# Rework of the last tile's edge sums and its normalisation tail on the PE and the vector engine

A Trainium2 kernel in raw Bass, reviewed for correctness before it was run.

## The reference

~~~python
import numpy as np
import jax
import jax.numpy as jnp
def _softmax(x, axis=-1):
    return jax.nn.softmax(x, axis=axis)
def _gelu(x):
    return jax.nn.gelu(x, approximate=True)
def _silu(x):
    return jax.nn.silu(x)
def _sigmoid(x):
    return jax.nn.sigmoid(x)
def _layernorm(x, axis=-1, eps=1e-05):
    m = jnp.mean(x, axis=axis, keepdims=True)
    v = jnp.var(x, axis=axis, keepdims=True)
    return (x - m) / jnp.sqrt(v + eps)
def _scatter_add(tgt, idx, src, axis=0):
    return tgt.at[idx].add(src)
def _segment_sum(src, seg, n):
    return jax.ops.segment_sum(src, seg, n)
kernel_name = 'mk_adj_resnorm_d1_adj_r2_b0c785'
def setup_inputs(seed: int=0):
    np.random.seed(seed)
    _w = jnp.asarray
    def _rec_inputs():
        import jax
        import jax.numpy as jnp
        _gk = jax.random.key(seed)
        x = -0.0005207 + 1.001 * jax.random.normal(jax.random.fold_in(_gk, 1), (4096, 128), jnp.float32)
        _a = jax.random.bernoulli(jax.random.fold_in(_gk, 2), 0.00390625, (4096, 4096))
        _a = jnp.logical_or(_a, jnp.swapaxes(_a, -1, -2))
        _a = jnp.logical_or(_a, jnp.eye(4096, dtype=bool))
        adj = _a.astype(jnp.int32)
        return (x, adj)
    x, adj = _rec_inputs()
    def _L0_gnn_setup():
        import jax, jax.numpy as jnp
        import numpy as np
        N = 4096
        IN_CH = 128
        HID = 128
        NEG_INF = -1000000000.0
        key = jax.random.key(seed)
        ks = jax.random.split(key, 7)
        inlayer = jax.random.normal(ks[0], (N, IN_CH), dtype=jnp.float32)
        adj_mat = jax.random.randint(ks[1], (N, N), 0, 2, dtype=jnp.int32)
        s0 = (6.0 / (IN_CH + HID)) ** 0.5
        s1 = (6.0 / (HID + 1)) ** 0.5
        W = jax.random.uniform(ks[2], (HID, IN_CH), jnp.float32, -s0, s0)
        w1 = jax.random.uniform(ks[3], (1, HID), jnp.float32, -s1, s1)
        b1 = jax.random.uniform(ks[4], (1,), jnp.float32, -s1, s1)
        w2 = jax.random.uniform(ks[5], (1, HID), jnp.float32, -s1, s1)
        b2 = jax.random.uniform(ks[6], (1,), jnp.float32, -s1, s1)
        return {'inlayer': inlayer, 'adj_mat': adj_mat, 'W': W, 'w1': w1, 'b1': b1, 'w2': w2, 'b2': b2}
    _L0_gnn_all = _L0_gnn_setup()
    _L0_gnn_in = {k: v for k, v in _L0_gnn_all.items() if k in ('W', 'w1', 'b1', 'w2', 'b2')}
    del _L0_gnn_all
    return {'x': x, 'adj': adj, 'L0_gnn_W': _L0_gnn_in['W'], 'L0_gnn_w1': _L0_gnn_in['w1'], 'L0_gnn_b1': _L0_gnn_in['b1'], 'L0_gnn_w2': _L0_gnn_in['w2'], 'L0_gnn_b2': _L0_gnn_in['b2']}
def reference(x, adj, L0_gnn_W, L0_gnn_w1, L0_gnn_b1, L0_gnn_w2, L0_gnn_b2):
    import jax
    import jax.numpy as jnp
    def _L0_gnn_ref(inlayer, adj_mat, W, w1, b1, w2, b2):
        import jax, jax.numpy as jnp
        import numpy as np
        N = 4096
        IN_CH = 128
        HID = 128
        NEG_INF = -1000000000.0
        in_fts = W @ inlayer.T
        f1 = (w1 @ in_fts).T + b1
        f2 = (w2 @ in_fts).T + b2
        logits = f1 + f2.T
        bias_mat = jnp.where(adj_mat > 0, 0.0, NEG_INF).astype(logits.dtype)
        coefs = jax.nn.softmax(jax.nn.leaky_relu(logits) + bias_mat, axis=-1)
        vals = coefs @ inlayer
        return vals
    x = _layernorm(x + _L0_gnn_ref(x, adj, L0_gnn_W, L0_gnn_w1, L0_gnn_b1, L0_gnn_w2, L0_gnn_b2), axis=-1)
    return x
_drawn_inputs = setup_inputs
def setup_inputs(seed=0):
    import zlib
    import numpy as np
    out = dict(_drawn_inputs(seed))
    spreads = {}
    factors = {}
    for name, (base, spread) in spreads.items():
        noise = np.random.default_rng([zlib.crc32(name.encode()), seed]).standard_normal(out[name].shape)
        drawn = base * np.exp(spread * noise) if base else spread * noise
        out[name] = jnp.asarray(drawn.astype(out[name].dtype))
    for name, factor in factors.items():
        out[name] = (out[name] * factor).astype(out[name].dtype)
    return out
~~~

## The kernel before

This version passed the check below.

Parts that the change does not touch are left out, as marked.

~~~python
from contextlib import ExitStack
import concourse.bass as bass
from concourse import mybir
ALU = mybir.AluOpType
ACT = mybir.ActivationFunctionType
F32 = mybir.dt.float32
F16 = mybir.dt.float16
BF16 = mybir.dt.bfloat16
FP8 = mybir.dt.float8e5
I32 = mybir.dt.int32
U32 = mybir.dt.uint32
I8 = mybir.dt.int8
AX_X = mybir.AxisListType.X
P = 128
SQ = 32
NEG_SLOPE = 0.01
NEG_INF = 1.0e9
EPS = 1.0e-5
SCALE = 64.0
LOW = 2048.0
TINY = 2.0 ** -60
F2_SPAN = 13.8
F_ABS = 31.0
X_MAX = 510.0
X_MIN = 0.25
EDGE = -68.0
MINUS = 0x3C3C3C3C
PLUS = 0x80808080
def gat_kernel(nc, x, adj, W, w1, b1, w2, b2, out):
    N, D = x.shape
    NT = N // P
    QT = 4
    NQ = NT // QT
    A = P // SQ
    JA = N // A
    NK = JA // SQ
    KB = 4
    NB = NK // KB
    G = P // SQ
    DV = D + 1
    BCH = 4
    CN = NK // BCH
    NXB = NK // KB
    TB = G * JA
# ... lines 45 to 50 left out
    with ExitStack() as ctx:
        def sb(name, shape, dt):
            return ctx.enter_context(nc.sbuf_tensor(name, shape, dt))
        def sem(name):
            return ctx.enter_context(nc.semaphore(name))
# ... lines 56 to 86 left out
        wrow = sb("wrow", [2, P], F32)
        f1s = sb("f1s", [P, A, NK], F32)
        alike = sb("alike", [P, P], F32)
        nf1l = sb("nf1l", [P, A * NK], F32)
        f1n = sb("f1n", [P, NT], F32)
        stat = sb("stat", [P, 4], F32)
        stmax = sb("stmax", [2, 2], F32)
        stdiag = sb("stdiag", [2, 4], F32)
        gst = sb("gst", [P, 4], F32)
        rng = sb("rng", [P, 4], F32)
        flag = sb("flag", [P, 1], I32)
        nF2 = sb("nF2", [P, 1], F32)
        be = sb("be", [P, NK], F32)
        de = sb("de", [P, NK], F32)
        cs = sb("cs", [P, 2, NK], F32)
        dlow = sb("dlow", [P, 2, NK], F32)
        gsum = sb("gsum", [P, NT], F32)
        mrow = sb("mrow", [P, NT], F32)
        ea = sb("ea", [P, 2, NT], F32)
        ac = sb("ac", [P, 2, NT], F32)
        xt8 = sb("xt8", [P, NB], F32)
        xt1 = sb("xt1", [P, 1], F32)
        xeps = sb("xeps", [P, DV], F32)
        ntot = sb("ntot", [P, QT, DV], F32)
        rec = sb("rec", [P, QT], F32)
        bns = sb("bns", [P, 2, QT, 6], F32)
        mv = sb("mv", [P, 2, QT, 2], F32)
        vpe = sb("vpe", [P, QT], F32)
        mhalf = sb("mhalf", [P, QT], F32)
        rstd = sb("rstd", [P, 2, QT], F32)
        nmr = sb("nmr", [P, 2, QT], F32)
        own = sb("own", [P, 4, QT], F32)
        rec_l, vpe_l, rstd_l, nmr_l = (own[:, i] for i in range(4))
        gnmax = sb("gnmax", [P, 1], F32)
        gden = sb("gden", [P, 1], F32)
        ps = ctx.enter_context(nc.psum_tensor("ps", [P, 8, 512], F32))
        STAT_BANK = (3, 7)
        FIRST = 2
        ORDER = (1, 0, 2, 3)
        w_in = sem("w_in")
        w12_in = sem("w12_in")
        brow_in = sem("brow_in")
        b12_made = sem("b12_made")
        b12_ready = sem("b12_ready")
        f2l_act = sem("f2l_act")
        gram_made = sem("gram_made")
        den_step = sem("den_step")
        xl_in = [sem(f"xl_in{i}") for i in range(BCH)]
        xn_in = sem("xn_in")
        nat_in = [sem(f"nat_in{i}") for i in range(QT)]
        ident_zero = sem("ident_zero")
        same_step = sem("same_step")
        consts_ready = sem("consts_ready")
        pick_ready = sem("pick_ready")
        v_made = sem("v_made")
        vsb_ready = sem("vsb_ready")
        xv_ready = sem("xv_ready")
        f2l_ready = sem("f2l_ready")
        f2b_ready = sem("f2b_ready")
        w12_made = sem("w12_made")
        w12_ready = sem("w12_ready")
        x_turned = sem("x_turned")
        xT_ready = sem("xT_ready")
        f1_made = sem("f1_made")
        f1s_ready = sem("f1s_ready")
        alike_ready = sem("alike_ready")
        nf1_made = sem("nf1_made")
        nf1l_ready = sem("nf1l_ready")
        f1n_ready = sem("f1n_ready")
        stat_ready = sem("stat_ready")
        stat_turned = sem("stat_turned")
        stmax_ready = sem("stmax_ready")
        diag_ready = sem("diag_ready")
        gst_made = sem("gst_made")
        gst_ready = sem("gst_ready")
        nF2_ready = sem("nF2_ready")
        rng_step = sem("rng_step")
        exp_ready = sem("exp_ready")
        cs_ready = [sem(f"cs_ready{m}") for m in range(2)]
        den_hi = [sem(f"den_hi{m}") for m in range(2)]
        den_ready = [sem(f"den_ready{m}") for m in range(2)]
        rows_ready = sem("rows_ready")
        row_step = sem("row_step")
        ea_ready = sem("ea_ready")
        y_act = sem("y_act")
        y1_act = sem("y1_act")
        y_ready = [sem(f"y_ready{m}") for m in range(2)]
        hi_ready = [sem(f"hi_ready{m}") for m in range(2)]
        table_ready = [sem(f"table_ready{m}") for m in range(2)]
        xt1_ready = sem("xt1_ready")
        xsum_made = sem("xsum_made")
        xeps_ready = sem("xeps_ready")
        sign_ready = sem("sign_ready")
        cast_done = sem("cast_done")
        comb_done = sem("comb_done")
        turn_done = sem("turn_done")
        plus_ready = sem("plus_ready")
        minus_made = sem("minus_made")
        sums_made = sem("sums_made")
        sums_out = sem("sums_out")
        sums_added = sem("sums_added")
        low_lifted = sem("low_lifted")
        total_ready = sem("total_ready")
        rec_ready = sem("rec_ready")
        y_done = sem("y_done")
        bn_step = sem("bn_step")
        mv_ready = sem("mv_ready")
        pool_step = sem("pool_step")
        rstd_ready = sem("rstd_ready")
        out_ready = sem("out_ready")
        last_step = sem("last_step")
        last_var_ready = sem("last_var_ready")
        last_rstd_ready = sem("last_rstd_ready")
        last_ready = sem("last_ready")
        last_scale_step = sem("last_scale_step")
        tile_ready = sem("tile_ready")
        last_stored = sem("last_stored")
        out_stored = sem("out_stored")
        end_stored = sem("end_stored")
        flag_ready = sem("flag_ready")
        g_adj_in = sem("g_adj_in")
        g_f2_made = sem("g_f2_made")
        g_f2_ready = sem("g_f2_ready")
        g_step = sem("g_step")
        g_max_ready = sem("g_max_ready")
        g_exp_ready = sem("g_exp_ready")
        g_turned = sem("g_turned")
        g_pt_ready = sem("g_pt_ready")
        g_sum_made = sem("g_sum_made")
        g_out_ready = sem("g_out_ready")
        g_rstd = sem("g_rstd")
        g_stored = sem("g_stored")
        steps_begun = {e.engine: sem(f"steps_begun_{n}") for n, e in
# ... lines 220 to 222 left out
        EARLY = 4
        AHEAD = 3
# ... lines 225 to 237 left out
        def store_end(eng, g):
            eng.dma_start(out_t[NT - 1, g], post[g * SQ:(g + 1) * SQ, 1, 0, QT - 1, 0:D]).then_inc(end_stored, 16)
        @block.sync
        def _(sp):
# ... lines 242 to 257 left out
            with sp.If(go):
# ... lines 259 to 264 left out
                with sp.Fori(2, NQ // 2) as turn:
                    load_quad(2 * turn)
                    load_quad(2 * turn + 1)
                sp.wait_ge(out_ready, NQ - 1)
                for g in range(G):
                    sp.dma_start(out_u[NQ // 2 - 1, g][:, 0:QT], ybt[g * SQ:(g + 1) * SQ, 0]).then_inc(last_stored, 16)
                for i, cs_done in enumerate(((0, 1), (2,))):
                    sp.wait_ge(last_ready, i + 1)
                    for c in cs_done:
                        sp.dma_start(out_t[NT - QT + c], post[:, 1, 0, c, 0:D]).then_inc(last_stored, 16)
                sp.wait_ge(out_stored, 16 * G * (NQ // 2 - 1))
                sp.wait_ge(last_stored, 16 * (G + QT - 1))
                sp.wait_ge(tile_ready, 1)
# ... lines 278 to 295 left out
        def _(pool):
# ... lines 297 to 312 left out
            for i, m in enumerate((1, 0)):
                pool.wait_ge(den_hi[m], 1)
                pool.tensor_scalar(dlow[:, m], btv[m][:, :, D], -LOW, None, ALU.mult).then_inc(den_step, 1)
                pool.wait_ge(den_step, i + 1)
                pool.wait_ge(cs_ready[m], 1)
                pool.tensor_tensor(btv[m][:, :, DV + D], dlow[:, m], cs[:, m, :], ALU.add).then_inc(den_ready[m], 1)
            def load_rows(h):
                for g in range(G):
                    pool.dma_start(xn[g * SQ:(g + 1) * SQ, h * NT // 2:(h + 1) * NT // 2, :],
                                   x_h[h, g]).then_inc(xn_in, 16)
            pool.wait_ge(gst_ready, 1)
            pool.tensor_tensor(rng[:, 0:1], gst[:, 0:1], gst[:, 1:2], ALU.add).then_inc(rng_step, 1)
            pool.tensor_scalar(rng[:, 1:2], gst[:, 0:1], gst[:, 1:2], None, ALU.max).then_inc(rng_step, 1)
            pool.wait_ge(rng_step, 2)
            pool.tensor_scalar(rng[:, 0:1], rng[:, 0:1], F2_SPAN, None, ALU.is_le).then_inc(rng_step, 1)
            pool.wait_ge(f1n_ready, G)
            pool.tensor_scalar(gsum[:, :], f1n[:, :], gst[:, 0:1], None, ALU.add).then_inc(row_step, 1)
            pool.tensor_scalar(ea[:, 1, :], f1n[:, :], NEG_SLOPE, None, ALU.mult).then_inc(row_step, 1)
            pool.wait_ge(row_step, 2)
            pool.tensor_scalar(mrow[:, :], gsum[:, :], 0.0, NEG_SLOPE, ALU.min, ALU.mult).then_inc(row_step, 1)
            pool.tensor_scalar(ea[:, 0, :], gsum[:, :], 0.0, None, ALU.max).then_inc(row_step, 1)
            pool.wait_ge(row_step, 4)
            pool.tensor_tensor(mrow[:, :], mrow[:, :], ea[:, 0, :], ALU.add).then_inc(row_step, 1)
            pool.wait_ge(row_step, 5)
            pool.tensor_tensor(ea[:, 0, :], gsum[:, :], mrow[:, :], ALU.subtract)
            pool.tensor_tensor(ea[:, 1, :], ea[:, 1, :], mrow[:, :], ALU.subtract).then_inc(ea_ready, 1)
            pool.wait_ge(gst_ready, 2)
            pool.tensor_scalar(rng[:, 2:3], gst[:, 2:3], rng[:, 1:2], F_ABS, ALU.add, ALU.is_le).then_inc(rng_step, 1)
            pool.tensor_scalar(rng[:, 3:4], gst[:, 3:4], (SCALE * X_MAX) ** 2, rng[:, 0:1], ALU.is_le,
                               ALU.mult).then_inc(rng_step, 1)
            pool.wait_ge(rng_step, 5)
            pool.tensor_scalar(rng[:, 1:2], gst[:, 3:4], (SCALE * X_MIN) ** 2 * N, rng[:, 2:3], ALU.is_ge,
                               ALU.mult).then_inc(rng_step, 1)
            pool.wait_ge(rng_step, 6)
            pool.tensor_scalar(flag[:, :], rng[:, 1:2], rng[:, 3:4], None, ALU.mult).then_inc(flag_ready, 1)
            pool.wait_ge(f1_made, 2)
            load_rows(0)
            go = fast(pool)
            with pool.If(go):
                def rows(q, s):
                    pool.wait_ge(mv_ready, q + 1)
                    apart(pool)
                    pool.tensor_scalar(nmr[:, s], mv[:, s, :, 0], -1.0, None, ALU.mult)
                    pool.tensor_scalar(vpe[:, :], mv[:, s, :, 1], EPS, None, ALU.add).then_inc(pool_step, 1)
                    pool.wait_ge(pool_step, 2 * q + 1)
                    pool.tensor_tensor(rstd[:, s], vpe[:, :], mhalf[:, :], ALU.pow).then_inc(pool_step, 1)
                    pool.wait_ge(pool_step, 2 * q + 2)
                    pool.tensor_tensor(nmr[:, s], nmr[:, s], rstd[:, s], ALU.mult).then_inc(rstd_ready, 1)
                def store(u):
                    pool.wait_ge(out_ready, 2 * u + 2)
# ... lines 363 to 371 left out
                for i, (c, w) in enumerate(((0, 2), (2, 1), (3, 1))):
                    pool.wait_ge(last_var_ready, i + 1)
                    pool.tensor_tensor(rstd_l[:, c:c + w], vpe_l[:, c:c + w], mhalf[:, 0:w],
                                       ALU.pow).then_inc(last_rstd_ready, 1)
                    if c < QT - 1:
                        pool.tensor_scalar(nmr_l[:, c:c + w], mv[:, 1, c:c + w, 0], -1.0, None,
                                           ALU.mult).then_inc(last_scale_step, 1)
                        pool.wait_ge(last_scale_step, 2 * i + 1)
                        pool.wait_ge(last_rstd_ready, i + 1)
                        pool.tensor_tensor(nmr_l[:, c:c + w], nmr_l[:, c:c + w], rstd_l[:, c:c + w],
                                           ALU.mult).then_inc(last_scale_step, 1)
            with pool.Else():
                load_rows(1)
                with pool.Fori(0, NT) as t:
                    pool.wait_ge(mv_ready, t + 1)
                    apart(pool)
                    pool.tensor_scalar(vpe[:, 0:1], mv[:, 0, 0, 1:2], EPS, None, ALU.add).then_inc(pool_step, 1)
                    pool.wait_ge(pool_step, t + 1)
                    pool.tensor_tensor(rstd[:, 0, 0:1], vpe[:, 0:1], mhalf[:, 0:1], ALU.pow).then_inc(g_rstd, 1)
            pool.nop()
        @block.scalar
        def _(act):
# ... lines 394 to 514 left out
            with act.If(go):
# ... lines 516 to 535 left out
                LEAD = 6
# ... lines 537 to 561 left out
                def evacuate_minus(c):
                    t = NT - QT + c
                    act.wait_ge(minus_made, t - EARLY + 1)
                    act.activation(post[:, 1, 1, c, :], ps[:, 2 * c + 1, 0:2 * DV], ACT.Copy,
                                   scale=ac[:, 1, t:t + 1]).then_inc(sums_out, 1)
                def normalise_last(i, c, w):
                    act.wait_ge(last_scale_step, 2 * (i + 1))
# ... lines 569 to 591 left out
        def _(dve):
            def f2_products(i, n0, n1, s0=None, between=None):
                w = n1 - n0
                s0 = n0 if s0 is None else s0
                dve.wait_ge(xl_in[n0 // CN], 16 * A)
                dve.tensor_tensor(xv.rearrange("p (n d) -> p n d", n=NK)[:, n0:n1, :],
                                  xl.rearrange("p (n d) -> p n d", n=NK)[:, n0:n1, :],
                                  vsb[:, None, 0:D].to_broadcast([P, w, D]), ALU.mult).then_inc(xv_ready, 1)
                if between:
                    between()
                dve.wait_ge(xv_ready, i + 1)
                dve.tensor_reduce(f2l[:, s0:n1], xv.rearrange("p (n d) -> p n d", n=NK)[:, s0:n1, :], AX_X,
                                  ALU.add).then_inc(f2l_ready, 1)
            def f2_rows():
                dve.transpose(f2b.rearrange("p (b r k) -> p b k r", r=SQ, k=KB),
                              f2l.rearrange("p (b k o) -> p b k o", k=KB, o=1).to_broadcast([P, NB, KB, SQ])
                              ).then_inc(f2b_ready, 1)
            def spread_f1(part, n0, n1, bank, at):
                w = n1 - n0
                dve.wait_ge(f1_made, part + 1)
                dve.scalar_tensor_tensor(out=f1s[:, :, n0:n1],
                                         in0=ps[:, bank, None, at:at + w].to_broadcast([P, A, w]),
                                         scalar=b12[:, 0:1],
                                         in1=same.rearrange("p (a s) -> p a s", a=A)[:, :, 0:1].to_broadcast([P, A, w]),
                                         op0=ALU.add, op1=ALU.mult).then_inc(f1s_ready, 1)
            def stat_max(j, c0, c1):
                w = c1 - c0
# ... lines 619 to 622 left out
                dve.tensor_scalar(stdiag[0:w, c0:c1], ident[0:w, 0:w], stmax[0:w, j:j + 1], None,
                                  ALU.mult).then_inc(diag_ready, 1)
            def stat_out(j, c0, c1):
                dve.wait_ge(gst_made, j + 1)
                dve.tensor_copy(gst[:, c0:c1], ps[:, STAT_BANK[j], 64 + c0:64 + c1]).then_inc(gst_ready, 1)
                dve.wait_ge(gst_ready, j + 1)
            def scale_x(m, h, i0=0):
                w = CN - i0
                dve.tensor_tensor(ybuf[:, h, i0:], xl_chunk(h)[:, i0:],
                                  cs[:, m, h * CN + i0:(h + 1) * CN, None].to_broadcast([P, w, D]),
                                  ALU.mult).then_inc(y_ready[m], 1)
            def low_x(m, h):
                part = slice(h * CN, (h + 1) * CN)
                dve.wait_ge(hi_ready[m], h + 1 if m else ORDER.index(h) + 1)
                dve.scalar_tensor_tensor(out=btv[m][:, part, DV:DV + D], in0=btv[m][:, part, 0:D], scalar=-LOW,
                                         in1=ybuf[:, h], op0=ALU.mult, op1=ALU.add).then_inc(table_ready[m], 1)
            def cast(t, c, q):
                dve.wait_ge(nat_in[c], 16 * A * (q + 1))
                dve.tensor_scalar(mn[:, c % 2], nat[:, c], 0, EDGE, ALU.is_gt, ALU.mult).then_inc(cast_done, 1)
            def combine(t, c):
                dve.wait_ge(cast_done, t + 1)
# ... lines 644 to 646 left out
            def turn(t, c):
                dve.wait_ge(comb_done, t + 1)
                if not (isinstance(t, int) and t < QT):
                    dve.wait_ge(sums_made, t - QT + 1)
                dve.transpose(turned[c].rearrange("p (b g s) -> p g b s", b=NB, g=G),
                              mn_w[c % 2].rearrange("p (g b r) -> p g b r", g=G, b=NB)).then_inc(turn_done, 1)
            def plus(t, c):
                dve.wait_ge(turn_done, t + 1)
                dve.tensor_scalar(plus_w[c], turned[c], PLUS, 1, ALU.bitwise_and,
                                  ALU.logical_shift_right).then_inc(plus_ready, 1)
            dve.wait_ge(consts_ready, 1)
            dve.tensor_reduce(pick[:, :], ident.rearrange("p (a r) -> p r a", a=A), AX_X,
                              ALU.add).then_inc(pick_ready, 1)
            dve.wait_ge(pick_ready, 1)
            dve.tensor_scalar(alike.rearrange("p (c s) -> p c s", c=A), pick[:, None, :].to_broadcast([P, A, SQ]),
                              -1.0, None, ALU.mult).then_inc(alike_ready, 1)
            dve.wait_ge(w12_made, 1)
            dve.tensor_copy(w12[:, :], ps[:, 7, 256:258]).then_inc(w12_ready, 1)
# ... lines 665 to 687 left out
            stat_out(0, 0, 2)
            dve.tensor_scalar(nF2[:, :], gst[:, 0:1], -1.0, None, ALU.mult).then_inc(nF2_ready, 1)
            cast(0, 0, 0)
            combine(0, 0)
# ... lines 692 to 697 left out
            dve.wait_ge(xT_ready, NB)
            dve.tensor_reduce(xt1[:, :], xt8[:, :], AX_X, ALU.add).then_inc(xt1_ready, 1)
            cast(1, 1, 0)
            combine(1, 1)
# ... lines 702 to 730 left out
            with dve.If(go):
# ... lines 732 to 737 left out
                def moments(q, s):
                    if isinstance(q, int) and q == 0:
                        dve.wait_ge(xeps_ready, 1)
                    dve.wait_ge(xn_in, (16 * G if q < 4 else 32 * G) if isinstance(q, int) else 8 * G * (q - s))
                    dve.wait_ge(sums_out, QT * (q + 1))
                    dve.tensor_tensor(post[:, s, 0], post[:, s, 0], post[:, s, 1], ALU.add).then_inc(sums_added, 1)
                    dve.wait_ge(sums_added, q + 1)
                    dve.tensor_tensor(post[:, s, 1, :, 0:DV], post[:, s, 0, :, DV:2 * DV],
                                      xeps[:, None, :].to_broadcast([P, QT, DV]), ALU.add).then_inc(low_lifted, 1)
                    dve.wait_ge(low_lifted, q + 1)
                    dve.scalar_tensor_tensor(out=ntot[:, :, :], in0=post[:, s, 1, :, 0:DV], scalar=1.0 / LOW,
                                             in1=post[:, s, 0, :, 0:DV], op0=ALU.mult,
                                             op1=ALU.add).then_inc(total_ready, 1)
                    dve.wait_ge(total_ready, q + 1)
                    dve.reciprocal(rec[:, :], ntot[:, :, D]).then_inc(rec_ready, 1)
                    dve.wait_ge(rec_ready, q + 1)
                    if not (isinstance(q, int) and q < 2):
                        dve.wait_ge(out_stored, 8 * G * (q - s))
                    apart(dve)
                    for c in range(QT):
                        dve.scalar_tensor_tensor(out=ybt[:, s, c, :], in0=ntot[:, c, 0:D], scalar=rec[:, c:c + 1],
                                                 in1=xn[:, bass.ds(QT * q + c, 1), :].rearrange("p o d -> p (o d)"),
                                                 op0=ALU.mult, op1=ALU.add).then_inc(y_done, 1)
                    dve.wait_ge(y_done, QT * (q + 1))
                    for c in range(QT):
                        dve.bn_stats(bns[:, s, c, :], ybt[:, s, c, :]).then_inc(bn_step, 1)
                    dve.wait_ge(bn_step, QT * (q + 1))
                    apart(dve)
                    for c in range(QT):
                        ins = dve.bn_aggr(mv[:, s, c, :], bns[:, s, c, :])
                    ins.then_inc(mv_ready, 1)
                def quad(q, s):
                    pair(2 * q, q, 0)
                    moments(q - 2, s)
                    pair(2 * q + 1, q, 1)
                pair(2, 1, 0)
                pair(3, 1, 1)
                quad(2, 0)
                quad(3, 1)
                with dve.Fori(2, NQ // 2) as turn_q:
                    quad(2 * turn_q, 0)
                    quad(2 * turn_q + 1, 1)
                q, s = NQ - 1, 1
                steps = 0
                def step(ins):
                    nonlocal steps
                    steps += 1
                    ins.then_inc(last_step, 1)
                def finish(c, w):
                    total, rows = post[:, s, 1, c:c + w, DV:2 * DV], post[:, s, 0, c:c + w, 0:D]
                    step(dve.scalar_tensor_tensor(out=total, in0=low_part(c, w), scalar=1.0 / LOW,
                                                  in1=post[:, s, 0, c:c + w, 0:DV], op0=ALU.mult, op1=ALU.add))
                    dve.wait_ge(last_step, steps)
                    step(dve.reciprocal(rec_l[:, c:c + w], total[:, :, D]))
                    dve.wait_ge(last_step, steps)
                    for i in range(w):
                        step(dve.scalar_tensor_tensor(out=rows[:, i], in0=total[:, i, 0:D],
                                                      scalar=rec_l[:, c + i:c + i + 1], in1=xn[:, QT * q + c + i, :],
                                                      op0=ALU.mult, op1=ALU.add))
                    dve.wait_ge(last_step, steps)
                    for i in range(w):
                        step(dve.bn_stats(bns[:, s, c + i, :], rows[:, i]))
                    dve.wait_ge(last_step, steps)
                    for i in range(w):
                        step(dve.bn_aggr(mv[:, s, c + i, :], bns[:, s, c + i, :]))
                    dve.wait_ge(last_step, steps)
                    dve.tensor_scalar(vpe_l[:, c:c + w], mv[:, s, c:c + w, 1], EPS, None,
                                      ALU.add).then_inc(last_var_ready, 1)
                def low_part(c, w):
                    return post[:, s, 1, c:c + w, 0:DV] if c == 0 else post[:, s, 0, c:c + w, DV:2 * DV]
                def lift(c):
                    dve.wait_ge(sums_out, QT * q + c + 1)
                    low = post[:, s, 1, c, DV:2 * DV]
                    step(dve.tensor_tensor(low, low, xeps[:, :], ALU.add))
                def join(c):
                    t = QT * q + c
                    dve.wait_ge(sums_made, t + 1)
                    dve.wait_ge(last_step, steps)
                    step(dve.scalar_tensor_tensor(out=post[:, s, 0, c], in0=ps[:, 2 * c, 0:2 * DV],
                                                  scalar=ac[:, 0, t:t + 1], in1=post[:, s, 1, c], op0=ALU.mult,
                                                  op1=ALU.add))
                    dve.wait_ge(last_step, steps)
                moments(NQ - 2, 0)
                dve.wait_ge(xn_in, 32 * G)
                dve.wait_ge(rstd_ready, NQ - 2)
                dve.wait_ge(sums_out, QT * q + 2)
                step(dve.tensor_tensor(post[:, s, 0, 0:2], post[:, s, 0, 0:2], post[:, s, 1, 0:2], ALU.add))
                dve.wait_ge(last_step, steps)
                step(dve.tensor_tensor(post[:, s, 1, 0:2, 0:DV], post[:, s, 0, 0:2, DV:2 * DV],
                                       xeps[:, None, :].to_broadcast([P, 2, DV]), ALU.add))
                dve.wait_ge(last_step, steps)
                finish(0, 2)
                lift(2)
                join(2)
                finish(2, 1)
                lift(3)
                join(3)
                finish(3, 1)
                dve.wait_ge(last_rstd_ready, 3)
                rows = post[:, s, 0, QT - 1, 0:D]
                dve.tensor_scalar(rows, rows, mv[:, s, QT - 1, 0:1], rstd_l[:, QT - 1:QT], ALU.subtract,
                                  ALU.mult).then_inc(tile_ready, 1)
            with dve.Else():
                f2r = bt[:, 0].bitcast(F32)[:, 0:N]
                z = bt[:, 1].bitcast(F32)[:, 0:N]
                s_nat = sgn[:, :].rearrange("p t n -> p (t n)").bitcast(F32)
                pT = msk[:, 0:2].rearrange("p t m n -> p (t m n)").bitcast(F32)
                dve.wait_ge(sign_ready, EARLY)
                dve.wait_ge(sums_made, EARLY)
                for j in range(2 * A):
                    dve.wait_ge(g_f2_made, j + 1)
                    dve.tensor_copy(f2r[:, j * 512:(j + 1) * 512].rearrange("p (t g s) -> p t g s", g=G, s=SQ),
                                    ps[:, j % 2, :].rearrange("p (t s g) -> p t g s", g=G, s=SQ)).then_inc(g_f2_ready, 1)
                dve.wait_ge(g_f2_ready, 2 * A)
                dve.wait_ge(xn_in, 32 * G)
                STEPS = 7
                with dve.Fori(0, NT) as t:
                    dve.tensor_scalar(z, f2r, f1n[:, bass.ds(t, 1)], None, ALU.add).then_inc(g_step, 1)
                    dve.wait_ge(g_step, STEPS * t + 1)
                    dve.scalar_tensor_tensor(out=z, in0=z, scalar=NEG_SLOPE, in1=z, op0=ALU.mult,
                                             op1=ALU.max).then_inc(g_step, 1)
                    dve.wait_ge(g_adj_in, 16 * G * (t + 1))
                    dve.tensor_scalar(s_nat.rearrange("p (t g s) -> p t g s", g=G, s=SQ),
                                      nat[:, 0, :].rearrange("p (t s g) -> p t g s", g=G, s=SQ), 0, 1.0,
                                      ALU.is_gt, ALU.subtract).then_inc(g_step, 1)
                    dve.wait_ge(g_step, STEPS * t + 3)
                    dve.scalar_tensor_tensor(out=s_nat, in0=s_nat, scalar=NEG_INF, in1=z, op0=ALU.mult,
                                             op1=ALU.add).then_inc(g_step, 1)
                    dve.wait_ge(g_step, STEPS * t + 4)
                    dve.tensor_reduce(gnmax[:, 0:1], s_nat, AX_X, ALU.max, negate=True).then_inc(g_max_ready, 1)
                    for j in range(NXB):
                        dve.wait_ge(g_turned, NXB * t + j + 1)
                        dve.tensor_copy(pT[:, j * 512:(j + 1) * 512], ps[:, j % 2, :]).then_inc(g_pt_ready, 1)
                    dve.reciprocal(rec[:, 0:1], gden[:, 0:1]).then_inc(g_step, 1)
                    dve.wait_ge(g_step, STEPS * t + 5)
                    dve.wait_ge(g_sum_made, t + 1)
                    dve.scalar_tensor_tensor(out=ybt[:, 0, 0, :], in0=ps[:, 2, 0:D], scalar=rec[:, 0:1],
                                             in1=xn[:, bass.ds(t, 1), :].rearrange("p o d -> p (o d)"),
                                             op0=ALU.mult, op1=ALU.add).then_inc(g_step, 1)
                    dve.wait_ge(g_step, STEPS * t + 6)
                    dve.bn_stats(bns[:, 0, 0, :], ybt[:, 0, 0, :]).then_inc(g_step, 1)
                    dve.wait_ge(g_step, STEPS * t + 7)
                    apart(dve)
                    dve.bn_aggr(mv[:, 0, 0, :], bns[:, 0, 0, :]).then_inc(mv_ready, 1)
                    dve.wait_ge(g_rstd, t + 1)
                    apart(dve)
                    dve.tensor_scalar(ybt[:, 1, 0, :], ybt[:, 0, 0, :], mv[:, 0, 0, 0:1], rstd[:, 0, 0:1],
                                      ALU.subtract, ALU.mult).then_inc(g_out_ready, 1)
            dve.nop()
        @block.tensor
        def _(pe):
# ... lines 889 to 948 left out
            f1_columns(7)
            def edge_sums(c, m, n0=0, n1=NK, first=0, last=NK):
                for n in range(n0, n1):
                    ins = pe.matmul(ps[:, 2 * c + m, 0:2 * DV], mask_f[c][m][:, n // KB, n % KB, :], btv[m][:, n, :],
# ... lines 953 to 963 left out
            def plus_sums(h, tiles):
                pe.wait_ge(table_ready[0], ORDER.index(h) + 1)
                for t in tiles:
                    pe.wait_ge(plus_ready, t + 1)
                    ins = edge_sums(t, 0, h * CN, (h + 1) * CN, ORDER[0] * CN, (ORDER[-1] + 1) * CN)
                    if h == ORDER[-1]:
                        ins.then_inc(sums_made, 1)
            gram(0)
            gram(1)
# ... lines 973 to 979 left out
            pe.matmul(ps[:, 0, 0:D], xt1[:, 0:1].to_broadcast([P, P]), ident[:, :], start=True,
                      stop=True).then_inc(xsum_made, 1)
            pe.wait_ge(turn_done, 1)
            pe.wait_ge(den_ready[1], 1)
            minus_sums(0, 0)
            turn_stats(1, 2, 4)
            minus_sums(0, 1)
            minus_sums(0, 2)
            minus_sums(0, 3)
            widen_stats(1, 2, 4)
            pe.wait_ge(gst_ready, 1)
            pe.wait_ge(turn_done, 2)
            edge_sums(1, 1)
            pe.wait_ge(xT_ready, NB)
            pe.wait_ge(turn_done, 3)
            edge_sums(2, 1)
            pe.wait_ge(den_ready[0], 1)
            pe.wait_ge(xeps_ready, 1)
            plus_sums(ORDER[0], range(2))
            plus_sums(ORDER[1], range(2))
            plus_sums(ORDER[0], [2])
            plus_sums(ORDER[1], [2])
            plus_sums(ORDER[2], range(3))
            plus_sums(ORDER[3], range(3))
            pe.wait_ge(gst_ready, 2)
            pe.wait_ge(nf1l_ready, 2)
            pe.wait_ge(turn_done, 4)
            edge_sums(3, 1)
            for h in ORDER:
                plus_sums(h, [3])
            go = fast(pe)
            with pe.If(go):
                def tile(t, c):
                    pe.wait_ge(sums_out, t - QT + 1)
                    pe.wait_ge(turn_done, t + 1)
                    apart(pe)
                    edge_sums(c, 1).then_inc(minus_made, 1)
                    pe.wait_ge(plus_ready, t + 1)
                    apart(pe)
                    edge_sums(c, 0).then_inc(sums_made, 1)
                with pe.Fori(1, NQ) as q:
                    for c in range(QT):
                        tile(QT * q + c, c)
            with pe.Else():
                P_nat = sgn[:, :].rearrange("p t n -> p (t n)").bitcast(F32)
                pT = msk[:, 0:2].rearrange("p t m n -> p (t m n)").bitcast(F32)
                for j in range(2 * A):
                    a, half = j // 2, j % 2
                    if j >= 2:
                        pe.wait_ge(g_f2_ready, j - 1)
                    pe.matmul(ps[:, j % 2, :], ident[:, a * SQ:a * SQ + 1].to_broadcast([P, P]),
                              f2b[:, half * 512:(half + 1) * 512], start=True, stop=True).then_inc(g_f2_made, 1)
                pe.wait_ge(g_f2_ready, 2 * A)
                pe.wait_ge(xn_in, 32 * G)
                with pe.Fori(0, NT) as t:
                    pe.wait_ge(g_exp_ready, t + 1)
                    for j in range(NXB):
                        if j >= 2:
                            pe.wait_ge(g_pt_ready, NXB * t + j - 1)
                        for k in range(KB):
                            n = j * KB + k
                            ins = pe.transpose(ps[:, j % 2, k * P:(k + 1) * P], P_nat[:, n * P:(n + 1) * P], ident[:, :])
                        ins.then_inc(g_turned, 1)
                    pe.wait_ge(g_pt_ready, NXB * t + NXB)
                    for n in range(NK):
                        ins = pe.matmul(ps[:, 2, 0:D], pT[:, n * P:(n + 1) * P], xn[:, n, :],
                                        start=(n == 0), stop=(n == NK - 1))
                    ins.then_inc(g_sum_made, 1)
            pe.nop()
_INS = ["x", "adj", "L0_gnn_W", "L0_gnn_w1", "L0_gnn_b1", "L0_gnn_w2", "L0_gnn_b2"]
def kernel(**inputs):
    import numpy as np
    import concourse.bacc as bacc
    from concourse.bass_utils import run_bass_kernel_spmd
    nc = bacc.Bacc("TRN2", target_bir_lowering=False, num_devices=1)
    arrays, args = {}, []
    for name in _INS:
        a = np.ascontiguousarray(inputs[name])
        arrays[f"in_{name}"] = a
        args.append(nc.dram_tensor(f"in_{name}", a.shape, mybir.dt.from_np(a.dtype), kind="ExternalInput").ap())
    out = nc.dram_tensor("out", inputs["x"].shape, F32, kind="ExternalOutput").ap()
# ... lines 1061 to 1064 left out
~~~

## The change

The change shortens the tail after the last adjacency tile. The PE peels the last quad out of its loop and splits the last tile's plus sums in two: first the denominator and low columns into bank 6, then the high columns into bank 0. While the high columns are still being summed, the vector engine builds the rest of the numerator, the denominator, its reciprocal and the residual. One multiply-add on bank 0 then finishes the row before its moments are taken.

~~~diff
--- before.py
+++ after.py
@@ -116,8 +116,10 @@
         rstd = sb("rstd", [P, 2, QT], F32)
         nmr = sb("nmr", [P, 2, QT], F32)
         own = sb("own", [P, 4, QT], F32)
         rec_l, vpe_l, rstd_l, nmr_l = (own[:, i] for i in range(4))
+        ac_low = sb("ac_low", [P, 1], F32)
+        ac_rec = sb("ac_rec", [P, 1], F32)
         gnmax = sb("gnmax", [P, 1], F32)
         gden = sb("gden", [P, 1], F32)
         ps = ctx.enter_context(nc.psum_tensor("ps", [P, 8, 512], F32))
         STAT_BANK = (3, 7)
@@ -182,8 +184,9 @@
         turn_done = sem("turn_done")
         plus_ready = sem("plus_ready")
         minus_made = sem("minus_made")
         sums_made = sem("sums_made")
+        rest_made = sem("rest_made")
         sums_out = sem("sums_out")
         sums_added = sem("sums_added")
         low_lifted = sem("low_lifted")
         total_ready = sem("total_ready")
@@ -782,8 +785,18 @@
                 def step(ins):
                     nonlocal steps
                     steps += 1
                     ins.then_inc(last_step, 1)
+                def moments_last(c, w):
+                    rows = post[:, s, 0, c:c + w, 0:D]
+                    for i in range(w):
+                        step(dve.bn_stats(bns[:, s, c + i, :], rows[:, i]))
+                    dve.wait_ge(last_step, steps)
+                    for i in range(w):
+                        step(dve.bn_aggr(mv[:, s, c + i, :], bns[:, s, c + i, :]))
+                    dve.wait_ge(last_step, steps)
+                    dve.tensor_scalar(vpe_l[:, c:c + w], mv[:, s, c:c + w, 1], EPS, None,
+                                      ALU.add).then_inc(last_var_ready, 1)
                 def finish(c, w):
                     total, rows = post[:, s, 1, c:c + w, DV:2 * DV], post[:, s, 0, c:c + w, 0:D]
                     step(dve.scalar_tensor_tensor(out=total, in0=low_part(c, w), scalar=1.0 / LOW,
                                                   in1=post[:, s, 0, c:c + w, 0:DV], op0=ALU.mult, op1=ALU.add))
@@ -794,16 +807,9 @@
                         step(dve.scalar_tensor_tensor(out=rows[:, i], in0=total[:, i, 0:D],
                                                       scalar=rec_l[:, c + i:c + i + 1], in1=xn[:, QT * q + c + i, :],
                                                       op0=ALU.mult, op1=ALU.add))
                     dve.wait_ge(last_step, steps)
-                    for i in range(w):
-                        step(dve.bn_stats(bns[:, s, c + i, :], rows[:, i]))
-                    dve.wait_ge(last_step, steps)
-                    for i in range(w):
-                        step(dve.bn_aggr(mv[:, s, c + i, :], bns[:, s, c + i, :]))
-                    dve.wait_ge(last_step, steps)
-                    dve.tensor_scalar(vpe_l[:, c:c + w], mv[:, s, c:c + w, 1], EPS, None,
-                                      ALU.add).then_inc(last_var_ready, 1)
+                    moments_last(c, w)
                 def low_part(c, w):
                     return post[:, s, 1, c:c + w, 0:DV] if c == 0 else post[:, s, 0, c:c + w, DV:2 * DV]
                 def lift(c):
                     dve.wait_ge(sums_out, QT * q + c + 1)
@@ -829,13 +835,36 @@
                 finish(0, 2)
                 lift(2)
                 join(2)
                 finish(2, 1)
-                lift(3)
-                join(3)
-                finish(3, 1)
+                c, t = QT - 1, NT - 1
+                rows, rest, den = post[:, s, 0, c, 0:D], post[:, s, 1, c, 0:DV], post[:, s, 1, c, D:DV]
+                step(dve.tensor_scalar(ac_low[:, :], ac[:, 0, t:t + 1], 1.0 / LOW, None, ALU.mult))
+                dve.wait_ge(sums_out, NT)
+                low = post[:, s, 1, c, DV:2 * DV]
+                step(dve.tensor_tensor(low, low, xeps[:, :], ALU.add))
+                dve.wait_ge(last_step, steps)
+                step(dve.scalar_tensor_tensor(out=rest, in0=low, scalar=1.0 / LOW, in1=rest, op0=ALU.mult, op1=ALU.add))
+                dve.wait_ge(last_step, steps)
+                dve.wait_ge(rest_made, 1)
+                step(dve.scalar_tensor_tensor(out=rest, in0=ps[:, 2 * c, DV:2 * DV], scalar=ac_low[:, :], in1=rest,
+                                              op0=ALU.mult, op1=ALU.add))
+                dve.wait_ge(last_step, steps)
+                step(dve.scalar_tensor_tensor(out=den, in0=ps[:, 2 * c, D:DV], scalar=ac[:, 0, t:t + 1], in1=den,
+                                              op0=ALU.mult, op1=ALU.add))
+                dve.wait_ge(last_step, steps)
+                step(dve.reciprocal(rec_l[:, c:c + 1], den))
+                dve.wait_ge(last_step, steps)
+                step(dve.tensor_scalar(ac_rec[:, :], ac[:, 0, t:t + 1], rec_l[:, c:c + 1], None, ALU.mult))
+                step(dve.scalar_tensor_tensor(out=rows, in0=rest[:, 0:D], scalar=rec_l[:, c:c + 1], in1=xn[:, t, :],
+                                              op0=ALU.mult, op1=ALU.add))
+                dve.wait_ge(last_step, steps)
+                dve.wait_ge(sums_made, NT)
+                step(dve.scalar_tensor_tensor(out=rows, in0=ps[:, 0, 0:D], scalar=ac_rec[:, :], in1=rows,
+                                              op0=ALU.mult, op1=ALU.add))
+                dve.wait_ge(last_step, steps)
+                moments_last(c, 1)
                 dve.wait_ge(last_rstd_ready, 3)
-                rows = post[:, s, 0, QT - 1, 0:D]
                 dve.tensor_scalar(rows, rows, mv[:, s, QT - 1, 0:1], rstd_l[:, QT - 1:QT], ALU.subtract,
                                   ALU.mult).then_inc(tile_ready, 1)
             with dve.Else():
                 f2r = bt[:, 0].bitcast(F32)[:, 0:N]
@@ -1016,11 +1045,26 @@
                     edge_sums(c, 1).then_inc(minus_made, 1)
                     pe.wait_ge(plus_ready, t + 1)
                     apart(pe)
                     edge_sums(c, 0).then_inc(sums_made, 1)
-                with pe.Fori(1, NQ) as q:
+                with pe.Fori(1, NQ - 1) as q:
                     for c in range(QT):
                         tile(QT * q + c, c)
+                for c in range(QT - 1):
+                    tile(NT - QT + c, c)
+                c, t = QT - 1, NT - 1
+                pe.wait_ge(turn_done, t + 1)
+                edge_sums(c, 1).then_inc(minus_made, 1)
+                pe.wait_ge(plus_ready, t + 1)
+                for n in range(NK):
+                    ins = pe.matmul(ps[:, 2 * c, D:2 * DV], mask_f[c][0][:, n // KB, n % KB, :], btv[0][:, n, D:2 * DV],
+                                    start=(n == 0), stop=(n == NK - 1))
+                ins.then_inc(rest_made, 1)
+                pe.wait_ge(sums_out, NT - QT + 1)
+                for n in range(NK):
+                    ins = pe.matmul(ps[:, 0, 0:D], mask_f[c][0][:, n // KB, n % KB, :], btv[0][:, n, 0:D],
+                                    start=(n == 0), stop=(n == NK - 1))
+                ins.then_inc(sums_made, 1)
             with pe.Else():
                 P_nat = sgn[:, :].rearrange("p t n -> p (t n)").bitcast(F32)
                 pT = msk[:, 0:2].rearrange("p t m n -> p (t m n)").bitcast(F32)
                 for j in range(2 * A):
~~~

## The check

The check is the build for the chip, then a run in the instruction-level simulator with its race detector on. The run must end, and the outputs must be finite and agree with the reference within bounds. The ways it can end:

A. it passes
B. a data race: two accesses to the same memory (SBUF, PSUM or DRAM) that nothing orders, a PSUM bank conflict among them
C. a semaphore race: a wait that different increments can meet, or an increment or clear that is not ordered with a wait and can change what the wait sees
D. deadlock or hang: instructions wait on each other for ever, whether the build finds the cycle, the simulator stops, or the run times out
E. NaN or inf turns up in an output or on the way
F. wrong values: finite, but they differ from the reference by more than the check allows
G. a read of memory that was never written or still holds another tile's data, or an access out of bounds
H. the build refuses the kernel: no space, an operand or instruction that the hardware rules do not allow, or a check of the builder such as low-precision accumulation
I. the chip stops the program with an error

## The review, before the run

**Banks 6 and 7 on the PE (least trusted).** `tile(t, c)` begins with `pe.wait_ge(sums_out, t - QT + 1)`. This keeps the PE out of banks 2c and 2c+1 until ScalarE has evacuated the tile that used them four tiles earlier.

For t = 31, c = 3 that wait was `sums_out >= 28`, meaning tile 27 had left banks 6 and 7. The peeled code starts with `pe.wait_ge(turn_done, t + 1)` and goes straight to `edge_sums(c, 1)`, which writes bank 7. After `plus_ready` it writes `ps[:, 2 * c, D:2 * DV]`, which is bank 6. The next `sums_out` wait, for `NT - QT + 1` = 29, comes only after both.

Other edges that might supply the missing order:
- The last earlier PE wait on `sums_out` is in `tile(30, 2)`, for 27. That covers tiles 0 to 26, one short.
- `turn_done >= 32` comes from `turn(31)`, which waits for `sums_made >= 28`. That says the PE finished tile 27, not that ScalarE read it.
- Before `turn(31)`, the vector engine runs `moments(5, 1)`, which waits only for `sums_out >= 24`.
- `combine(31)` presumably needs ScalarE's sign of tile 31. With `LEAD = 6` and a four-tile `sgn`, that sign should sit near the evacuation of tile 25, before tile 27's. The ScalarE body is not shown, so this is inferred.
- `nat_in` and `cast_done` concern the adjacency load only.

No visible edge runs from ScalarE's read of banks 6 and 7 for tile 27 to these matmuls. In time the read is probably long finished, because the PE runs tiles 28 to 30 in between. A detector that goes by the order semaphores guarantee would still report it. The Trainium skill's page on PSUM asks for a semaphore guard per bank and quadrant between TensorE writes and ScalarE reads.

**Bank 0 for the high columns.** `pe.wait_ge(sums_out, NT - QT + 1)` is 29, so tile 28 has left banks 0 and 1. Safe. The vector engine reads bank 0 after `sums_made >= 32`.

**Bank 6 read by the vector engine.** `rest_made` gets one increment, on the last of 32 matmuls, and is awaited at 1. Later PE writes go to bank 0. Safe.

**Counts.**
- `sums_made`: 4 early, 24 in the loop (q = 1..6), 3 peeled and 1 at the end make 32.
- `minus_made`: 24 + 3 + 1 = 28, which is what `evacuate_minus(3)` waits for.
- `sums_out` reaches 32 without depending on the last plus sums, so there is no cycle.
- `last_var_ready` still reaches 3 through `moments_last(c, 1)`.

**Same-engine order on the vector engine.** Each dependent step has `dve.wait_ge(last_step, steps)` before it. `ac_low` is covered by the wait after the `xeps` add, and `ac_rec` by the wait after the residual step. Safe.

**`post` reuse.** `rest` and `low` are touched after `sums_out >= 32`, so ScalarE has written them. `rows` is written only by the vector engine here and stored after `tile_ready`. Safe.

**Layout and operand rules.** Columns D:2·DV are 130 fp32 at offset 128, inside one bank. Column 128 is the high denominator and 129..257 are the low part, matching the reads `D:DV` and `DV:2 * DV`. Each vector instruction has at most one PSUM tensor input. `start=(n == 0)` opens each group in its own bank.

**Numerics.** rest = minus_hi + (minus_low + xeps)/LOW + plus_low·ac/LOW. The denominator adds plus_den·ac, and the row is rest·rec + x + hi·ac·rec. This is the old sum regrouped, so only rounding changes.

**Dropped `apart(pe)`.** Earlier straight-line matmuls also run without it, so the omission looks harmless.

Everything but the first item closes. That one closes only if hidden ScalarE code orders tile 27's evacuation before `turn(31)`, or if the detector credits a wait with increments beyond the value it asked for.

A 0.24, B 0.70, C 0.01, D 0.01, E 0.01, F 0.01, G 0.005, H 0.01, I 0.005

Forecast: B

## The result

The version failed with a data race.

~~~text
PsumBankConflict: PSUM bank conflict (core 0): PE WRITE(ps) and the earlier Activation READ(ps) both use PSUM bank 7, partitions 0-31, and nothing orders them: the earlier instruction is Activation instruction #332 and engine PE is only synchronized with Activation instructions through #330. Two engines may not access one 2048-byte PSUM bank within the same 32-partition quadrant at the same time, reads included and whether or not their bytes overlap (here partitions 0-127 on Activation and 0-127 on PE): the bank is one single-ported RAM per partition and the hardware does not arbitrate. On trn2 the NEFF runs to completion and NRT reports TRAINIUM_NC_ERROR_TYPE_PSUM_COLLISION (NRT_EXEC_COMPLETED_WITH_ERR, code 1004), a colliding read can return corrupted data and a colliding Activation or DVE write is mostly dropped; measured for every pairing of a PE write, an Activation read or write and a DVE read or write in one block, clean across quadrants and across banks. Order the two with a semaphore wait, or put them on different banks. (neuron-cc's scheduler fences such pairs, in a pass concourse does not run; Tile serializes the accesses to each PSUM bank.)
Prior Instruction I-1373 : ACT Activation out=[dt.float32@post_set+1806:[[4128, 128], [1, 258]]] in=[dt.float32@ps_set+3584:[[4096, 128], [1, 258]], 0, dt.float32@ac_set+59:[[64, 128], [1, 1]], 0] func=ActivationFunctionType.Copy  update:S[sums_out]++1
Current Instruction I-3168 :  PE Matmult wait:S[turn_done]>=32 out=[dt.float32@ps_set+3584:[[4096, 128], [1, 258]]] in=[dt.float16@bt_set+8256:[[16512, 128], [1, 258]], dt.float8e5@msk_set+28672:[[32768, 128], [4, 128]]] start_tensor_calc=True stop_tensor_calc=False tile_size=(128, 128) tile_position=(0, 0) 
~~~

## The repair

A later version passed the same check. Against the failing version:

~~~diff
--- before.py
+++ after.py
@@ -1046,18 +1046,19 @@
                     pe.wait_ge(plus_ready, t + 1)
                     apart(pe)
                     edge_sums(c, 0).then_inc(sums_made, 1)
                 with pe.Fori(1, NQ - 1) as q:
                     for c in range(QT):
                         tile(QT * q + c, c)
                 for c in range(QT - 1):
                     tile(NT - QT + c, c)
                 c, t = QT - 1, NT - 1
+                pe.wait_ge(sums_out, t - QT + 1)
                 pe.wait_ge(turn_done, t + 1)
                 edge_sums(c, 1).then_inc(minus_made, 1)
                 pe.wait_ge(plus_ready, t + 1)
                 for n in range(NK):
                     ins = pe.matmul(ps[:, 2 * c, D:2 * DV], mask_f[c][0][:, n // KB, n % KB, :], btv[0][:, n, D:2 * DV],
                                     start=(n == 0), stop=(n == NK - 1))
                 ins.then_inc(rest_made, 1)
                 pe.wait_ge(sums_out, NT - QT + 1)
                 for n in range(NK):
~~~

## Why

**The fault.** The change peels the last tile (t = 31, c = 3) out of `tile(t, c)` by hand and loses the first line of that helper, `pe.wait_ge(sums_out, t - QT + 1)`. For this tile the lost wait asked for 31 - 4 + 1 = 28. It told the PE that ScalarE had emptied the two banks tile 27 had used. The peeled code opens with `pe.wait_ge(turn_done, t + 1)` and then runs `edge_sums(c, 1)`, which writes bank 2·3 + 1 = 7.

**The tool's message, decoded.** The earlier instruction is an `Activation` that reads `ps_set+3584`. At 512 fp32 per bank that is bank 7. Its scale is `ac_set+59`, and `ac` holds [2, 32] values per partition, so 59 is `ac[:, 1, 27]`: the minus sums of tile 27. It carries `update:S[sums_out]++1`.

The later instruction is a `Matmult` with `wait:S[turn_done]>=32`, writing the same bank with `start_tensor_calc=True`. Its `msk_set+28672` is 3·8192 + 4096, which is c = 3, m = 1, n = 0. So it is the first matmul of the peeled `edge_sums(c, 1)`.

**Why nothing else orders the two.** `pe.Fori(1, NQ - 1)` covers q = 1 to 6, tiles 4 to 27. The peeled calls to `tile` for tiles 28, 29 and 30 wait for `sums_out` at 25, 26 and 27. The 27th increment belongs to tile 26, one short.

The other wait in front of the matmul is `turn_done >= 32`. The vector engine's `turn(31)` waits for `sums_made >= 28`, which says that the PE has finished writing tile 27, not that ScalarE has read it. The last `moments` call before that turn is `moments(5, 1)`, whose `sums_out` wait is 24. The tool agrees that no hidden path helps: the reader is Activation instruction #332 and the PE is synchronized only through #330.

The next `sums_out` wait in the peeled code, `pe.wait_ge(sums_out, NT - QT + 1)`, is 29. It would cover tile 27, but it stands after both the bank 7 matmuls and the bank 6 group.

**The repair.** Its only added line is `pe.wait_ge(sums_out, t - QT + 1)` in front of the peeled `turn_done` wait. The increment it waits for is attached to the very activation that reads bank 7, so the order is real. This cures the fault and does not merely silence the check. It adds no cycle: tile 27's evacuation depends on sums the PE finished earlier, and the repaired version ran to its end and passed.

Nothing else in the change was touched. The split into `rest_made` and the high columns in bank 0, the new vector steps and the missing `apart(pe)` calls all stayed as they were and passed.

**Not settled.** The message names bank 7 only. The `rest_made` group writes bank 6 behind the same missing wait, and no visible line orders it either. Whether it would have been reported next is not run. The ScalarE code that evacuates the looped tiles is left out, so which activations are #330 and #331 cannot be told.

## On a chip

It could do harm: the Trainium skill's PSUM page says a PE write that meets a ScalarE read in one bank and quadrant raises `PSUM_COLLISION`, and colliding reads mostly return wrong data; an evacuation that came later still would read sums of tile 31 in place of tile 27. By the code the window looks unlikely to be hit, since the PE runs 64 matmuls for tile 30 after learning that tile 26 is evacuated, but nothing guarantees that; no chip run is shown.

## The review in hindsight

The review was right. What decided it was setting the peeled lines beside `tile` and working out the lost wait as a number: "For t = 31, c = 3 that wait was `sums_out >= 28`", against 27 from `tile(30, 2)`. It then tried each other edge that might stand in for the wait, and saw that `sums_made >= 28` reports the PE's own writing and not ScalarE's reading.

The ScalarE side was left as an inference and marked so, and the tool's "through #330" against #332 closed it in the direction the review expected. The review also declined to take the likely timing as an order, which is the point on which a pass could have been wrongly forecast. The parts it called safe, among them the bank 0 reuse, the semaphore counts and the regrouped numerics, are unchanged in the version that passed.

## What to carry to other kernels

When the last trip of a loop is written out by hand, set it beside the loop body and account for every wait the body had, above all those that free a PSUM bank for reuse. For each bank, name its last reader and find a wait whose value reaches that reader's own increment or one on a later compute instruction of its engine; one count short is a race unless some other edge orders the two. A wait on another engine's progress proves no more than what that engine had itself done and waited for by then, and a semaphore that says the bank was written does not say it was read. A wait placed later in the same block does not protect the writes in front of it.
